# A change to a kernel

A Trainium2 kernel in Tile. Each change is traced through the code before it is run; then its result is given, and at the end why.

## The inputs

From the reference program:

~~~python
kernel_name = 'mk_macaron_d1_jaxref_r8_c379bd'
def setup_inputs(seed: int=0):
    np.random.seed(seed)
    _w = jnp.asarray
    def _L0_attn_setup():
        import jax, jax.numpy as jnp
        import numpy as np
        import math
        DIM = 128
        NUM_HEADS = 16
        HEAD_DIM = DIM // NUM_HEADS
        MAX_BIAS = 8.0
        SCALE = HEAD_DIM ** (-0.5)
        def _alibi_slopes(n):
            def pow2(n):
                start = 2.0 ** (-2.0 ** (-(math.log2(n) - 3)))
                return [start * start ** i for i in range(n)]
            if math.log2(n).is_integer():
                return pow2(n)
            c = 2 ** math.floor(math.log2(n))
            return pow2(c) + _alibi_slopes(2 * c)[0::2][:n - c]
        def _rotate_half(t):
            t1, t2 = jnp.split(t, 2, axis=-1)
            return jnp.concatenate([-t2, t1], axis=-1)
        key = jax.random.key(seed)
        k1, k2, k3, k4 = jax.random.split(key, 4)
        B, N, C = (2, 256, DIM)
        x = jax.random.normal(k1, (B, N, C), dtype=jnp.float32)
        qkv_w = jax.random.normal(k2, (3 * C, C), dtype=jnp.float32) * C ** (-0.5)
        proj_w = jax.random.normal(k3, (C, C), dtype=jnp.float32) * C ** (-0.5)
        proj_b = jax.random.normal(k4, (C,), dtype=jnp.float32) * 0.01
        slopes = jnp.asarray(np.array(_alibi_slopes(NUM_HEADS), dtype=np.float32))
        return {'x': x, 'qkv_w': qkv_w, 'proj_w': proj_w, 'proj_b': proj_b, 'slopes': slopes}
    _L0_attn_in = _L0_attn_setup()
    def _L0_ffn_setup():
        import jax, jax.numpy as jnp
        import numpy as np
        D = 128
        F = 352
        E = 8
        TOP_K = 2
        key = jax.random.key(seed)
        ks = jax.random.split(key, 6)
        std = 0.02
        x = jax.random.normal(ks[0], (2, 256, D), dtype=jnp.float32)
        router_w = jax.random.normal(ks[1], (D, E), dtype=jnp.float32) * std
        w1 = jax.random.normal(ks[2], (E, D, F), dtype=jnp.float32) * std
        v1 = jax.random.normal(ks[3], (E, D, F), dtype=jnp.float32) * std
        w2 = jax.random.normal(ks[4], (E, F, D), dtype=jnp.float32) * std
        bias = jnp.zeros((D,), dtype=jnp.float32)
        return {'x': x, 'router_w': router_w, 'w1': w1, 'v1': v1, 'w2': w2, 'bias': bias}
    _L0_ffn_in = _L0_ffn_setup()
    _d = {'L0_attn_x': _L0_attn_in['x'], 'L0_attn_qkv_w': _L0_attn_in['qkv_w'], 'L0_attn_proj_w': _L0_attn_in['proj_w'], 'L0_attn_proj_b': _L0_attn_in['proj_b'], 'L0_attn_slopes': _L0_attn_in['slopes'], 'L0_ffn_router_w': _L0_ffn_in['router_w'], 'L0_ffn_w1': _L0_ffn_in['w1'], 'L0_ffn_v1': _L0_ffn_in['v1'], 'L0_ffn_w2': _L0_ffn_in['w2'], 'L0_ffn_bias': _L0_ffn_in['bias']}
    _x0 = _d['L0_attn_x']
    _d['L0_attn_x'] = jax.random.normal(jax.random.fold_in(jax.random.key(seed), 1), (8, 256, 128), dtype=_x0.dtype)
    del _x0
    return _d
~~~

## The kernel

This version passes the check below.

~~~python
from contextlib import ExitStack
import concourse.bass as bass
import concourse.tile as tile
from concourse import mybir
from concourse.masks import make_identity
from concourse._compat import with_exitstack
F32 = mybir.dt.float32
I32 = mybir.dt.int32
AF = mybir.ActivationFunctionType
ALU = mybir.AluOpType
AX = mybir.AxisListType
P = 128
D = 128
E = 8
F = 352
FC = [(0, 128), (128, 128), (256, 96)]
NB, SEQ = 8, 256
NBLK = 4
TT = 4
TB = TT * P
H, HD = 16, 8
LN_EPS = 1e-5
LAG = 2
@with_exitstack
def tile_macaron(
    ctx: ExitStack,
    tc: tile.TileContext,
    x: bass.AP,
    qkv_wT: bass.AP,
    proj_wT: bass.AP,
    proj_b: bass.AP,
    slopes: bass.AP,
    router_w: bass.AP,
    w1: bass.AP,
    v1: bass.AP,
    w2: bass.AP,
    bias: bass.AP,
    rope: bass.AP,
    out: bass.AP,
):
    nc = tc.nc
    xf = x.rearrange("b (n p) d -> p (b n) d", p=P)
    of = out.rearrange("b (n p) d -> p (b n) d", p=P)
    const = ctx.enter_context(tc.tile_pool(name="const", bufs=1))
    res = ctx.enter_context(tc.tile_pool(name="res", bufs=1))
    work = ctx.enter_context(tc.tile_pool(name="work", bufs=2))
    PS = bass.MemoryType.PSUM
    ps_a = ctx.enter_context(tc.tile_pool(name="ps_a", bufs=4, space=PS))
    ps_b = ctx.enter_context(tc.tile_pool(name="ps_b", bufs=2, space=PS))
    ps_c = ctx.enter_context(tc.tile_pool(name="ps_c", bufs=2, space=PS))
    xs0 = []
    for b in range(NBLK):
        t = res.tile([P, TT, D], F32, tag=f"x0_{b}", name=f"x0_{b}")
        nc.sync.dma_start(t, xf[:, b * TT : (b + 1) * TT, :])
        xs0.append(t)
    rw = const.tile([P, E], F32, name="rw")
    nc.scalar.dma_start(rw, router_w)
    w1s = const.tile([P, E, F], F32, name="w1s")
    v1s = const.tile([P, E, F], F32, name="v1s")
    w2s = const.tile([P, E, len(FC), D], F32, name="w2s")
    hb = const.tile([P, D], F32, name="hb")
    pb = const.tile([P, D], F32, name="pb")
    sl = const.tile([P, H], F32, name="sl")
    for e in range(E):
        nc.sync.dma_start(w1s[:, e, :], w1[e])
        nc.scalar.dma_start(v1s[:, e, :], v1[e])
        nc.sync.dma_start(
            w2s[:, e, 0:2, :], w2[e, 0:256, :].rearrange("(c p) d -> p c d", p=P)
        )
        nc.scalar.dma_start(w2s[:96, e, 2, :], w2[e, 256:F, :])
        if e == 0:
            nc.scalar.dma_start(hb, bias.partition_broadcast(P))
    qkvT = const.tile([P, 3 * D], F32, name="qkvT")
    nc.sync.dma_start(qkvT, qkv_wT)
    pwT = const.tile([P, D], F32, name="pwT")
    nc.sync.dma_start(pwT, proj_wT)
    cs = const.tile([P, 2, 2, 2, HD], F32, name="cs")
    nc.sync.dma_start(cs, rope.rearrange("(n p) a b d -> p n a b d", p=P))
    nc.sync.dma_start(pb, proj_b.partition_broadcast(P))
    nc.sync.dma_start(sl, slopes.partition_broadcast(P))
    ident = const.tile([P, P], F32, name="ident")
    make_identity(nc, ident)
    eps = const.tile([P, 1], F32, name="eps")
    nc.vector.memset(eps, LN_EPS)
    tri = const.tile([P, E, E], F32, name="tri")
    nc.gpsimd.memset(tri, 1.0)
    nc.gpsimd.affine_select(
        out=tri, in_=tri, compare_op=ALU.is_gt, fill=0.0, base=0,
        pattern=[[1, E], [-1, E]], channel_multiplier=0,
    )
    qkpad = []
    for i in range(2):
        t = const.tile([P, 2, H, 32], F32, tag=f"qkp{i}", name=f"qkp{i}")
        nc.gpsimd.memset(t, 0.0)
        qkpad.append(t)
    alibi = const.tile([P, H, 2, SEQ], F32, name="alibi")
    def build_alibi():
        di = work.tile([P, 2, SEQ], I32, tag="di", name="di", bufs=1)
        nc.gpsimd.iota(di, pattern=[[-P, 2], [1, SEQ]], base=0, channel_multiplier=-1)
        df = work.tile([P, 2, SEQ], F32, tag="df", name="df", bufs=1)
        nc.vector.tensor_copy(df, di)
        nc.vector.tensor_scalar(df, df, 0.0, None, ALU.min)
        for h in range(H):
            nc.gpsimd.tensor_scalar(
                alibi[:, h, :, :], df, sl[:, h : h + 1], 8.0, ALU.mult, ALU.mult
            )
            yield
    def run(*gens):
        for g in gens:
            for _ in g:
                pass
    def ln_stats(xt, tag):
        st = work.tile([P, TT, 6], F32, tag="st", name=f"st_{tag}")
        mv = work.tile([P, TT, 2], F32, tag="mv", name=f"mv_{tag}", bufs=4)
        for t in range(TT):
            nc.vector.bn_stats(st[:, t, :], xt[:, t, :])
            nc.vector.bn_aggr(mv[:, t, :], st[:, t, :])
        rs = work.tile([P, TT], F32, tag="rs", name=f"rs_{tag}", bufs=4)
        nc.scalar.activation(rs, mv[:, :, 1], AF.Sqrt, bias=eps)
        return mv, rs
    def ln_apply(xt, stats, xn, xnT, tag):
        mv, rs = stats
        nc.vector.reciprocal(rs, rs)
        for t in range(TT):
            nc.vector.tensor_scalar(
                xn[:, t, :], xt[:, t, :], mv[:, t, 0:1], rs[:, t : t + 1],
                ALU.subtract, ALU.mult,
            )
        yield
        pt = ps_b.tile([P, TB], F32, tag="B", name=f"lnT_{tag}")
        for t in range(TT):
            nc.tensor.transpose(pt[:, t * P : (t + 1) * P], xn[:, t, :], ident)
        yield
        nc.scalar.copy(xnT, pt)
        yield
    def route(xnT, wt, tag):
        pl = ps_c.tile([P, TT, E], F32, tag="C", name=f"rl_{tag}")
        for t in range(TT):
            nc.tensor.matmul(pl[:, t, :], xnT[:, t * P : (t + 1) * P], rw, start=True, stop=True)
        yield
        mx = work.tile([P, TT], F32, tag="r_mx", name=f"r_mx_{tag}")
        sc = work.tile([P, TT, E], F32, tag="r_sc", name=f"r_sc_{tag}")
        sm = work.tile([P, TT], F32, tag="r_sm", name=f"r_sm_{tag}")
        full = [P, TT, E]
        nc.vector.tensor_reduce(mx, pl, AX.X, ALU.max)
        nc.vector.tensor_tensor(sc, pl, mx.unsqueeze(2).to_broadcast(full), ALU.subtract)
        nc.scalar.activation(sc, sc, AF.Exp)
        yield
        nc.vector.tensor_reduce(sm, sc, AX.X, ALU.add)
        nc.vector.reciprocal(sm, sm)
        nc.vector.tensor_tensor(sc, sc, sm.unsqueeze(2).to_broadcast(full), ALU.mult)
        yield
        quad = [P, TT, E, E]
        other = sc.unsqueeze(2).to_broadcast(quad)
        own = sc.unsqueeze(3).to_broadcast(quad)
        gt = work.tile(quad, F32, tag="r_gt", name=f"r_gt_{tag}")
        eq = work.tile(quad, F32, tag="r_eq", name=f"r_eq_{tag}")
        nc.vector.tensor_tensor(gt, other, own, ALU.is_gt)
        nc.vector.tensor_tensor(eq, other, own, ALU.is_equal)
        nc.vector.tensor_tensor(eq, eq, tri.unsqueeze(1).to_broadcast(quad), ALU.mult)
        yield
        nc.vector.tensor_tensor(gt, gt, eq, ALU.add)
        rank = work.tile(full, F32, tag="r_rank", name=f"r_rank_{tag}")
        nc.vector.tensor_reduce(rank, gt, AX.X, ALU.add)
        nc.vector.scalar_tensor_tensor(wt, rank, 1.5, sc, ALU.is_lt, ALU.mult)
        yield
    def ffn_in(i, b):
        return dict(
            xn=res.tile([P, TT, D], F32, tag=f"xn_{b}", name=f"xn{i}_{b}"),
            xnT=res.tile([P, TB], F32, tag=f"xnT_{b}", name=f"xnT{i}_{b}"),
            wt=res.tile([P, TT, E], F32, tag=f"wt_{b}", name=f"wt{i}_{b}"),
            xb=res.tile([P, TT, D], F32, tag=f"xb_{b}", name=f"xb{i}_{b}"),
        )
    def ffn_prep(i, b, xt, stats, io):
        nc.gpsimd.tensor_tensor(
            io["xb"], xt, hb.unsqueeze(1).to_broadcast([P, TT, D]), ALU.add
        )
        yield from ln_apply(xt, stats, io["xn"], io["xnT"], f"f{i}_{b}")
        yield from route(io["xnT"], io["wt"], f"f{i}_{b}")
    def scaled(i, b, e, io):
        xw = work.tile([P, TT, D], F32, tag="xw", name=f"xw{i}_{b}_{e}")
        nc.gpsimd.tensor_tensor(
            xw, io["xn"], io["wt"][:, :, e].unsqueeze(2).to_broadcast([P, TT, D]), ALU.mult
        )
        yield
        pt = ps_b.tile([P, TB], F32, tag="B", name=f"xwT{i}_{b}_{e}")
        for t in range(TT):
            nc.tensor.transpose(pt[:, t * P : (t + 1) * P], xw[:, t, :], ident)
        xwT = work.tile([P, TB], F32, tag="xwT", name=f"xwTs{i}_{b}_{e}")
        nc.scalar.copy(xwT, pt)
        yield xwT
    def ffn(i, ios, post, side):
        units = [(b, e) for b in range(NBLK) for e in range(E)]
        ahead = {}
        def start(n):
            if n < len(units):
                b, e = units[n]
                ahead[n] = scaled(i, b, e, ios[b])
                next(ahead[n])
        pend, posts, yts = [], [], {}
        def second():
            b, e, c, ht = pend.pop(0)
            n = FC[c][1]
            nc.tensor.matmul(
                yts[b], w2s[:n, e, c, :], ht[:n, :],
                start=(e == 0 and c == 0), stop=(e == E - 1 and c == len(FC) - 1),
            )
            if e == E - 1 and c == len(FC) - 1:
                posts.append(post(b, yts.pop(b)))
        start(0)
        xwT = next(ahead.pop(0))
        start(1)
        for n, (b, e) in enumerate(units):
            io = ios[b]
            nxt = None
            if e == 0:
                yts[b] = ps_c.tile([P, TB], F32, tag="C", name=f"yT{i}_{b}")
            for c, (f0, fn) in enumerate(FC):
                pg = ps_a.tile([P, TB], F32, tag="A", name=f"g{i}_{b}_{e}_{c}")
                pv = ps_a.tile([P, TB], F32, tag="A", name=f"v{i}_{b}_{e}_{c}")
                nc.tensor.matmul(
                    pg[:fn, :], w1s[:, e, f0 : f0 + fn], io["xnT"], start=True, stop=True
                )
                nc.tensor.matmul(
                    pv[:fn, :], v1s[:, e, f0 : f0 + fn], xwT, start=True, stop=True
                )
                gs = work.tile([P, TB], F32, tag="mid", name=f"gs{i}_{b}_{e}_{c}", bufs=4)
                nc.scalar.activation(gs[:fn, :], pg[:fn, :], AF.Gelu)
                ht = work.tile([P, TB], F32, tag="wide", name=f"ht{i}_{b}_{e}_{c}", bufs=9)
                nc.vector.tensor_tensor(ht[:fn, :], gs[:fn, :], pv[:fn, :], ALU.mult)
                pend.append((b, e, c, ht))
                if c == 1 and n + 1 < len(units):
                    nxt = next(ahead.pop(n + 1))
                if len(pend) > LAG:
                    second()
                for g in list(posts):
                    if next(g, "end") == "end":
                        posts.remove(g)
                side()
            start(n + 2)
            xwT = nxt
        while pend:
            second()
        run(*posts)
    def ffn_sum(i, b, yT, xb, to):
        ys = work.tile([P, TB], F32, tag="ys", name=f"ys{i}_{b}")
        nc.scalar.activation(ys, yT, AF.Copy, scale=0.5)
        yield
        pt = ps_b.tile([P, TT, D], F32, tag="B", name=f"yt{i}_{b}")
        for t in range(TT):
            nc.tensor.transpose(pt[:, t, :], ys[:, t * P : (t + 1) * P], ident)
        yield
        nc.vector.tensor_tensor(to, pt, xb, ALU.add)
        yield
    ios = [ffn_in(0, b) for b in range(NBLK)]
    nc.vector.tensor_scalar(hb, hb, 0.5, None, ALU.mult)
    stats = [ln_stats(xs0[b], f"f0_{b}") for b in range(NBLK)]
    for b in range(NBLK):
        run(ffn_prep(0, b, xs0[b], stats[b], ios[b]))
    x1b, an = {}, {}
    def post1(b, yT):
        x1 = work.tile([P, TT, D], F32, tag="x1", name=f"x1_{b}")
        yield from ffn_sum(0, b, yT, ios[b]["xb"], x1)
        x1b[b] = res.tile([P, TT, D], F32, tag=f"xb_{b}", name=f"x1b_{b}")
        an[b] = res.tile([P, TB], F32, tag=f"xnT_{b}", name=f"anT_{b}")
        nc.gpsimd.tensor_tensor(
            x1b[b], x1, pb.unsqueeze(1).to_broadcast([P, TT, D]), ALU.add
        )
        st = ln_stats(x1, f"a_{b}")
        yield
        xn = work.tile([P, TT, D], F32, tag="an", name=f"an_{b}")
        yield from ln_apply(x1, st, xn, an[b], f"a_{b}")
    seqs = {}
    def att_prep(s):
        blk, off = s // 2, (s % 2) * SEQ
        qT = work.tile([P, 4, SEQ], F32, tag="qT", name=f"qT_{s}")
        kT = work.tile([P, 4, SEQ], F32, tag="kT", name=f"kT_{s}")
        vs = work.tile([P, 2, D], F32, tag="vs", name=f"vs_{s}", bufs=3)
        seqs[s] = (qT, kT, vs)
        pads = []
        for t in range(2):
            pq = ps_c.tile([P, 3 * D], F32, tag="C", name=f"qkv_{s}_{t}")
            nc.tensor.matmul(
                pq, an[blk][:, off + t * P : off + (t + 1) * P], qkvT, start=True, stop=True
            )
            yield
            nc.scalar.copy(vs[:, t, :], pq[:, 2 * D :])
            qk = pq[:, : 2 * D].rearrange("p (a h d) -> p a h d", a=2, d=HD)
            t1 = work.tile([P, 2, H, HD], F32, tag="t1", name=f"t1_{s}_{t}")
            t2 = work.tile([P, 2, H, HD], F32, tag="t2", name=f"t2_{s}_{t}")
            def tab(i, d0, d1):
                return cs[:, t, i, :, d0:d1].unsqueeze(2).to_broadcast([P, 2, H, d1 - d0])
            h2 = HD // 2
            nc.vector.tensor_tensor(t1, qk, tab(0, 0, HD), ALU.mult)
            nc.vector.tensor_tensor(t2[:, :, :, 0:h2], qk[:, :, :, h2:HD], tab(1, 0, h2), ALU.mult)
            nc.vector.tensor_tensor(t2[:, :, :, h2:HD], qk[:, :, :, 0:h2], tab(1, h2, HD), ALU.mult)
            pad = qkpad[t]
            nc.gpsimd.tensor_tensor(pad[:, :, :, 0:HD], t1, t2, ALU.add)
            pads.append(pad)
            yield
        for a, dst in ((0, qT), (1, kT)):
            for g2 in range(2):
                pt = ps_b.tile([P, 2, SEQ], F32, tag="B", name=f"qkT_{s}_{a}_{g2}")
                for gi in range(2):
                    g = g2 * 2 + gi
                    for t in range(2):
                        nc.tensor.transpose(
                            pt[:, gi, t * P : (t + 1) * P],
                            pads[t][:, a, g * 4 : (g + 1) * 4, :].rearrange("p h d -> p (h d)"),
                            ident,
                        )
                if g2 == 0:
                    nc.scalar.copy(dst[:, 0:2, :], pt)
                else:
                    nc.vector.tensor_copy(dst[:, 2:4, :], pt)
                yield
    def scores(s, g, st):
        qT, kT, _ = seqs[s]
        ps = [
            ps_a.tile([P, 2, SEQ], F32, tag="A", name=f"s_{s}_{g}_{j}") for j in range(4)
        ]
        for qb in range(2):
            for j in range(4):
                r = slice(32 * j, 32 * j + HD)
                nc.tensor.matmul(
                    ps[j][:, qb, :], qT[r, g, qb * P : (qb + 1) * P], kT[r, g, :],
                    start=True, stop=True,
                )
        es = []
        for j in range(4):
            h = 4 * g + j
            neg = work.tile([P, 2, SEQ], F32, tag="mid", name=f"neg_{s}_{h}", bufs=4)
            ex = work.tile([P, 2, SEQ], F32, tag="wide", name=f"ex_{s}_{h}", bufs=9)
            for qb in range(2):
                nc.vector.tensor_tensor_reduce(
                    out=neg[:, qb, :], in0=ps[j][:, qb, :], in1=alibi[:, h, qb, :],
                    scale=-1.0, scalar=3.0e38, op0=ALU.add, op1=ALU.min,
                    accum_out=st["least"][:, qb, h : h + 1],
                )
                nc.scalar.activation(
                    ex[:, qb, :], neg[:, qb, :], AF.Exp,
                    bias=st["least"][:, qb, h : h + 1], scale=-1.0,
                    accum_out=st["sum"][:, qb, h : h + 1],
                )
            es.append(ex)
        return es
    def values(s, g, es, st):
        _, _, vs = seqs[s]
        if g == 0:
            st["o"] = ps_c.tile([P, 2, D], F32, tag="C", name=f"o_{s}")
        ets = []
        def tr(j):
            pt = ps_b.tile([P, 2, SEQ], F32, tag="B", name=f"eT_{s}_{g}_{j}")
            for kc in range(2):
                for qb in range(2):
                    nc.tensor.transpose(
                        pt[:, kc, qb * P : (qb + 1) * P],
                        es[j][:, qb, kc * P : (kc + 1) * P], ident,
                    )
            et = work.tile([P, 2, SEQ], F32, tag="et", name=f"et_{s}_{g}_{j}", bufs=3)
            if j == 3:
                nc.scalar.copy(et, pt)
            else:
                nc.vector.tensor_copy(et, pt)
            ets.append(et)
        def av(j):
            h = 4 * g + j
            c = slice(h * HD, (h + 1) * HD)
            for qb in range(2):
                for kc in range(2):
                    nc.tensor.matmul(
                        st["o"][:, qb, c], ets[j][:, kc, qb * P : (qb + 1) * P], vs[:, kc, c],
                        start=(kc == 0), stop=(kc == 1),
                    )
        tr(0)
        for j in range(1, 4):
            tr(j)
            av(j - 1)
        av(3)
    x2 = {}
    def att_post(s, st):
        blk, t0 = s // 2, (s % 2) * 2
        if t0 == 0:
            x2[blk] = res.tile([P, TT, D], F32, tag=f"x0_{blk}", name=f"x2_{blk}")
        rs = work.tile([P, 2, H], F32, tag="ars", name=f"ars_{s}")
        nc.vector.reciprocal(rs, st["sum"])
        o = work.tile([P, 2, D], F32, tag="o", name=f"os_{s}")
        for qb in range(2):
            nc.vector.tensor_tensor(
                o[:, qb, :].rearrange("p (h d) -> p h d", d=HD),
                st["o"][:, qb, :].rearrange("p (h d) -> p h d", d=HD),
                rs[:, qb, :].unsqueeze(2).to_broadcast([P, H, HD]), ALU.mult,
            )
        yield
        pt = ps_b.tile([P, SEQ], F32, tag="B", name=f"oT_{s}")
        for qb in range(2):
            nc.tensor.transpose(pt[:, qb * P : (qb + 1) * P], o[:, qb, :], ident)
        oT = work.tile([P, SEQ], F32, tag="oT", name=f"oTs_{s}")
        nc.scalar.copy(oT, pt)
        yield
        pp = ps_c.tile([P, 2, D], F32, tag="C", name=f"pr_{s}")
        for qb in range(2):
            nc.tensor.matmul(
                pp[:, qb, :], oT[:, qb * P : (qb + 1) * P], pwT, start=True, stop=True
            )
        nc.vector.tensor_tensor(
            x2[blk][:, t0 : t0 + 2, :], pp, x1b[blk][:, t0 : t0 + 2, :], ALU.add
        )
        yield
    ios2 = []
    def block_post(b):
        st = ln_stats(x2[b], f"f1_{b}")
        ios2.append(ffn_in(1, b))
        yield
        yield from ffn_prep(1, b, x2[b], st, ios2[b])
    alibi_gen = build_alibi()
    ffn(0, ios, post1, lambda: next(alibi_gen, None))
    run(alibi_gen)
    run(att_prep(0))
    side = []
    def advance(n):
        for _ in range(n):
            while side and next(side[0], "end") == "end":
                side.pop(0)
            if not side:
                return
    steps = [(s, g) for s in range(NB) for g in range(4)]
    pend, st = None, {}
    for s, g in steps:
        if g == 0:
            st[s] = dict(
                least=work.tile([P, 2, H], F32, tag="least", name=f"least_{s}"),
                sum=work.tile([P, 2, H], F32, tag="sum", name=f"sum_{s}"),
            )
            if s + 1 < NB:
                nxt = att_prep(s + 1)
                side.insert(0, nxt)
        es = scores(s, g, st[s])
        if pend is not None:
            ps_, pg_, pes = pend
            values(ps_, pg_, pes, st[ps_])
            if pg_ == 3:
                side.append(att_post(ps_, st[ps_]))
                if ps_ % 2 == 1:
                    side.append(block_post(ps_ // 2))
        pend = (s, g, es)
        advance(4)
        if g == 3 and s + 1 < NB:
            run(nxt)
    ps_, pg_, pes = pend
    values(ps_, pg_, pes, st[ps_])
    side.append(att_post(ps_, st[ps_]))
    side.append(block_post(ps_ // 2))
    run(*side)
    def post2(b, yT):
        y = work.tile([P, TT, D], F32, tag="y", name=f"y_{b}")
        yield from ffn_sum(1, b, yT, ios2[b]["xb"], y)
        nc.sync.dma_start(of[:, b * TT : (b + 1) * TT, :], y)
    ffn(1, ios2, post2, lambda: None)
def _rope():
    import numpy as np
    inv = (1.0 / 10000.0 ** (np.arange(0, HD, 2, dtype=np.float32) / np.float32(HD))).astype(np.float32)
    fr = (np.arange(SEQ, dtype=np.float32)[:, None] * inv[None, :]).astype(np.float64)
    sin, cos = np.sin(fr), np.cos(fr)
    cos = np.concatenate([cos, cos], axis=1)
    sin = np.concatenate([-sin, sin], axis=1)
    scale = HD ** -0.5
    table = np.stack(
        [np.stack([cos * scale, cos], axis=1), np.stack([sin * scale, sin], axis=1)], axis=1
    )
    return np.ascontiguousarray(table.astype(np.float32))
def kernel(**inputs):
    import numpy as np
    import concourse.bacc as bacc
    from concourse.bass_utils import run_bass_kernel_spmd
    nc = bacc.Bacc("TRN2", target_bir_lowering=False, num_devices=1)
    given = {k: np.asarray(v) for k, v in inputs.items()}
    laid = {
        "x": given["L0_attn_x"],
        "qkv_wT": given["L0_attn_qkv_w"].T,
        "proj_wT": given["L0_attn_proj_w"].T,
        "proj_b": given["L0_attn_proj_b"],
        "slopes": given["L0_attn_slopes"],
        "router_w": given["L0_ffn_router_w"],
        "w1": given["L0_ffn_w1"],
        "v1": given["L0_ffn_v1"],
        "w2": given["L0_ffn_w2"],
        "bias": given["L0_ffn_bias"],
        "rope": _rope(),
    }
    arrays, args = {}, []
    for name, a in laid.items():
        a = np.ascontiguousarray(a)
        arrays[f"in_{name}_dram"] = a
        args.append(
            nc.dram_tensor(
                f"in_{name}_dram", a.shape, mybir.dt.from_np(a.dtype), kind="ExternalInput"
            ).ap()
        )
    args.append(nc.dram_tensor("out_0_dram", (NB, SEQ, D), F32, kind="ExternalOutput").ap())
    with tile.TileContext(nc) as tc:
        tile_macaron(tc, *args)
    r = run_bass_kernel_spmd(nc, [arrays], core_ids=[0])
    return r.results[0]["out_0_dram"]
~~~

## The check

Each version is built for the chip and then run in the instruction-level simulator with its race detector on. The run must end, and the outputs must be finite and agree with the reference within bounds. A version can fail by a data race, a semaphore race, a deadlock, NaN or inf, wrong values, a read of memory that it has not written, or a refusal by the build. The simulator fills memory that was never written with NaN and refuses most reads of bytes that still belong to an earlier tile. Tile gives a tile its slot at its first write; tiles of one tag take their slots in the order in which the code first writes them, while other ready work may be reordered; a deadlock over slots is found when the kernel is built.

## Change 1, to the kernel above

~~~diff
--- before.py
+++ after.py
@@ -93,6 +93,12 @@
         t = const.tile([P, 2, H, 32], F32, tag=f"qkp{i}", name=f"qkp{i}")
         nc.gpsimd.memset(t, 0.0)
         qkpad.append(t)
+    vpad = []
+    for i in range(2):
+        t = const.tile([P, 2, H, 32], F32, tag=f"vp{i}", name=f"vp{i}")
+        nc.gpsimd.memset(t, 0.0)
+        nc.gpsimd.memset(t[:, :, :, HD : HD + 1], 1.0)
+        vpad.append(t)
     alibi = const.tile([P, H, 2, SEQ], F32, name="alibi")
     def build_alibi():
         di = work.tile([P, 2, SEQ], I32, tag="di", name="di", bufs=1)
@@ -255,8 +261,11 @@
     ios = [ffn_in(0, b) for b in range(NBLK)]
     nc.vector.tensor_scalar(hb, hb, 0.5, None, ALU.mult)
     stats = [ln_stats(xs0[b], f"f0_{b}") for b in range(NBLK)]
-    for b in range(NBLK):
-        run(ffn_prep(0, b, xs0[b], stats[b], ios[b]))
+    run(ffn_prep(0, 0, xs0[0], stats[0], ios[0]))
+    def beside():
+        for b in range(1, NBLK):
+            yield from ffn_prep(0, b, xs0[b], stats[b], ios[b])
+        yield from build_alibi()
     x1b, an = {}, {}
     def post1(b, yT):
         x1 = work.tile([P, TT, D], F32, tag="x1", name=f"x1_{b}")
@@ -275,7 +284,7 @@
         blk, off = s // 2, (s % 2) * SEQ
         qT = work.tile([P, 4, SEQ], F32, tag="qT", name=f"qT_{s}")
         kT = work.tile([P, 4, SEQ], F32, tag="kT", name=f"kT_{s}")
-        vs = work.tile([P, 2, D], F32, tag="vs", name=f"vs_{s}", bufs=3)
+        vs = vpad[s % 2]
         seqs[s] = (qT, kT, vs)
         pads = []
         for t in range(2):
@@ -284,7 +293,9 @@
                 pq, an[blk][:, off + t * P : off + (t + 1) * P], qkvT, start=True, stop=True
             )
             yield
-            nc.scalar.copy(vs[:, t, :], pq[:, 2 * D :])
+            nc.scalar.copy(
+                vs[:, t, :, 0:HD], pq[:, 2 * D :].rearrange("p (h d) -> p h d", d=HD)
+            )
             qk = pq[:, : 2 * D].rearrange("p (a h d) -> p a h d", a=2, d=HD)
             t1 = work.tile([P, 2, H, HD], F32, tag="t1", name=f"t1_{s}_{t}")
             t2 = work.tile([P, 2, H, HD], F32, tag="t2", name=f"t2_{s}_{t}")
@@ -340,14 +351,12 @@
                 nc.scalar.activation(
                     ex[:, qb, :], neg[:, qb, :], AF.Exp,
                     bias=st["least"][:, qb, h : h + 1], scale=-1.0,
-                    accum_out=st["sum"][:, qb, h : h + 1],
                 )
             es.append(ex)
         return es
-    def values(s, g, es, st):
+    def values(s, g, es):
         _, _, vs = seqs[s]
-        if g == 0:
-            st["o"] = ps_c.tile([P, 2, D], F32, tag="C", name=f"o_{s}")
+        po = ps_c.tile([P, SEQ], F32, tag="C", name=f"o_{s}_{g}")
         ets = []
         def tr(j):
             pt = ps_b.tile([P, 2, SEQ], F32, tag="B", name=f"eT_{s}_{g}_{j}")
@@ -365,33 +374,40 @@
             ets.append(et)
         def av(j):
             h = 4 * g + j
-            c = slice(h * HD, (h + 1) * HD)
-            for qb in range(2):
-                for kc in range(2):
-                    nc.tensor.matmul(
-                        st["o"][:, qb, c], ets[j][:, kc, qb * P : (qb + 1) * P], vs[:, kc, c],
-                        start=(kc == 0), stop=(kc == 1),
-                    )
+            for kc in range(2):
+                nc.tensor.matmul(
+                    po[32 * j : 32 * (j + 1), :], vs[:, kc, h, :], ets[j][:, kc, :],
+                    start=(kc == 0), stop=(kc == 1),
+                )
         tr(0)
         for j in range(1, 4):
             tr(j)
             av(j - 1)
         av(3)
+        oT = work.tile([P, SEQ], F32, tag="og", name=f"og_{s}_{g}")
+        nc.scalar.copy(oT, po)
+        return oT
+    def normalize(s, g, oT, st):
+        if g == 0:
+            st["o"] = work.tile([P, 2, D], F32, tag="o", name=f"os_{s}")
+        pt = ps_b.tile([P, 2, 4, 32], F32, tag="B", name=f"ogT_{s}_{g}")
+        for qb in range(2):
+            nc.tensor.transpose(
+                pt[:, qb, :, :].rearrange("p j d -> p (j d)"), oT[:, qb * P : (qb + 1) * P], ident
+            )
+        rs = work.tile([P, 2, 4], F32, tag="ars", name=f"ars_{s}_{g}")
+        nc.vector.reciprocal(rs, pt[:, :, :, HD])
+        w = 4 * HD
+        nc.vector.tensor_tensor(
+            st["o"][:, :, g * w : (g + 1) * w].rearrange("p q (j d) -> p q j d", d=HD),
+            pt[:, :, :, 0:HD], rs.unsqueeze(3).to_broadcast([P, 2, 4, HD]), ALU.mult,
+        )
     x2 = {}
     def att_post(s, st):
         blk, t0 = s // 2, (s % 2) * 2
         if t0 == 0:
             x2[blk] = res.tile([P, TT, D], F32, tag=f"x0_{blk}", name=f"x2_{blk}")
-        rs = work.tile([P, 2, H], F32, tag="ars", name=f"ars_{s}")
-        nc.vector.reciprocal(rs, st["sum"])
-        o = work.tile([P, 2, D], F32, tag="o", name=f"os_{s}")
-        for qb in range(2):
-            nc.vector.tensor_tensor(
-                o[:, qb, :].rearrange("p (h d) -> p h d", d=HD),
-                st["o"][:, qb, :].rearrange("p (h d) -> p h d", d=HD),
-                rs[:, qb, :].unsqueeze(2).to_broadcast([P, H, HD]), ALU.mult,
-            )
-        yield
+        o = st["o"]
         pt = ps_b.tile([P, SEQ], F32, tag="B", name=f"oT_{s}")
         for qb in range(2):
             nc.tensor.transpose(pt[:, qb * P : (qb + 1) * P], o[:, qb, :], ident)
@@ -413,9 +429,9 @@
         ios2.append(ffn_in(1, b))
         yield
         yield from ffn_prep(1, b, x2[b], st, ios2[b])
-    alibi_gen = build_alibi()
-    ffn(0, ios, post1, lambda: next(alibi_gen, None))
-    run(alibi_gen)
+    first = beside()
+    ffn(0, ios, post1, lambda: next(first, None))
+    run(first)
     run(att_prep(0))
     side = []
     def advance(n):
@@ -425,35 +441,38 @@
             if not side:
                 return
     steps = [(s, g) for s in range(NB) for g in range(4)]
-    pend, st = None, {}
+    pend, done, st = None, None, {}
+    def onward():
+        nonlocal done
+        if done is not None:
+            s, g = done[:2]
+            normalize(*done, st[s])
+            if g == 3:
+                side.append(att_post(s, st[s]))
+                if s % 2 == 1:
+                    side.append(block_post(s // 2))
+        done = None
+        if pend is not None:
+            s, g, es = pend
+            done = (s, g, values(s, g, es))
     for s, g in steps:
         if g == 0:
-            st[s] = dict(
-                least=work.tile([P, 2, H], F32, tag="least", name=f"least_{s}"),
-                sum=work.tile([P, 2, H], F32, tag="sum", name=f"sum_{s}"),
-            )
+            st[s] = dict(least=work.tile([P, 2, H], F32, tag="least", name=f"least_{s}"))
             if s + 1 < NB:
                 nxt = att_prep(s + 1)
                 side.insert(0, nxt)
         es = scores(s, g, st[s])
-        if pend is not None:
-            ps_, pg_, pes = pend
-            values(ps_, pg_, pes, st[ps_])
-            if pg_ == 3:
-                side.append(att_post(ps_, st[ps_]))
-                if ps_ % 2 == 1:
-                    side.append(block_post(ps_ // 2))
+        onward()
         pend = (s, g, es)
         advance(4)
         if g == 3 and s + 1 < NB:
             run(nxt)
-    ps_, pg_, pes = pend
-    values(ps_, pg_, pes, st[ps_])
-    side.append(att_post(ps_, st[ps_]))
-    side.append(block_post(ps_ // 2))
+    onward()
+    pend = None
+    onward()
     run(*side)
     def post2(b, yT):
-        y = work.tile([P, TT, D], F32, tag="y", name=f"y_{b}")
+        y = work.tile([P, TT, D], F32, tag="x1", name=f"y_{b}")
         yield from ffn_sum(1, b, yT, ios2[b]["xb"], y)
         nc.sync.dma_start(of[:, b * TT : (b + 1) * TT, :], y)
     ffn(1, ios2, post2, lambda: None)
~~~

### Trace

1. Hunks in order.
 - H1 adds const tiles `vp0`, `vp1`, [128,2,16,32] F32, 4096 B each, filled 0 with column 8 set to 1.
 - H2 preps block 0 up front; blocks 1..3 and `build_alibi` move into `beside()`.
 - H3/H4: `vs` becomes `vpad[s % 2]`; the ACT copy writes columns 0:8 of each head. Tag `vs` goes.
 - H5 drops `accum_out` from Exp and the `sum` tile.
 - H6: `values` uses a `po` [128,256] per group (tag C), four 32-row matmul groups, then a copy to new tag `og`; `normalize` transposes into tag B and writes `st["o"]`.
 - H7: `att_post` loses its division and one yield.
 - H8: the ffn side generator is `first`.
 - H9: `onward` makes a two-step-late pipeline.
 - H10: `y` moves to tag `x1`.

2. Space, in bytes per partition with 32 B padding.
 - const: rw 32, w1s 11264, v1s 11264, w2s 12288, hb/pb 1024, sl 64, qkvT 1536, pwT 512, cs 256, ident 512, eps 32, tri 256, qkp 8192, vp 8192, alibi 32768. Sum 88192.
 - res: x0, xn, xnT, xb 8192 each, wt 512. Sum 33280.
 - work: di+df 4096, st/mv/rs 192+128+128, r_* 4736, xw+xwT 8192, mid 8192, wide 18432, ys/x1/an 12288, qT+kT 16384, t1+t2 4096, least 256, et 6144, ars 64, o/oT/og 6144. Sum 89472.
 - Total 210944. The Trainium skill's SBUF page gives 224 KiB less 16 KiB, about 208 KiB. It fits by about 1,900 B; renaming `y` to `x1` makes the room.
 - PSUM: pool counts 4+2+2 are unchanged, and `po` and `ogT` take 1024 B each, inside a bank.

3. Is wt/xnT of block 1..3 written before its reader in program order? `ffn_prep` yields 3 (`ln_apply`) + 5 (`route`) = 8 times, so `wt_1`, `wt_2`, `wt_3` are written by side calls 8, 16, 24. There are three calls per unit. The first read of block 1 is `start(8)` at the end of unit 6, after call 21; block 2's is after unit 14, block 3's after unit 22. `hb` is halved before any of them. Posts start in unit 8 (LAG 2), after call 24, and `xb_0` exists for `post1` from the up-front `ffn_prep` of block 0. The call total is 96 against 24 + 16 alibi, and `run(first)` drains the rest.

4. Slots during that overlap. `rl_f0_1` (tag C) is written at call 4 and read at call 5, while yT0_0 holds the other slot; yT0_1 comes only in unit 8. `lnT` (tag B) is written at calls 2, 10, 18 and copied one call later. Between calls 10 and 11 one `xwT` is written and copied, using the second slot. The mv/rs tags have 4 slots: `a_0` waits only for f0_0, used up before `ffn`. No cycle.

5. vpad contents. The two memsets are on GpSimd over the same partitions, and Tile orders the overlapping writes. Copies touch only 0:8, so column 8 stays 1 and 9:32 stay 0. Every byte of a stationary slice `vs[:, kc, h, :]` is written.

6. Can `att_prep(s+2)` overwrite vpad[s%2] before `values(s,3)` reads it? At step (s+1,0) the generator is created, but its first `next` comes in `advance(4)`, after `onward()` has issued `values(s,3)`. The copy therefore follows the reading matmuls in program order and Tile adds the wait. Two buffers suffice. Those matmuls depend on nothing issued after the copy.

7. Matmul geometry. lhsT is [128 keys, 32], rhs [128 keys, 256 queries], out `po[32j:32j+32, :]`. Output starts 0/32/64/96 are the legal column tiles in the tensor engine page. Is one group's start flag harmful to another? The PSUM page's zero region is bank × written quadrant; each j owns one whole quadrant, and its kc=0 and kc=1 are issued before the next j's. All 128 rows are written before `nc.scalar.copy(oT, po)`.

8. Values. Row 32j+d holds Σ ex·v, and row 32j+8 holds Σ ex. The transpose gives pt[q, qb, j, d]; `pt[:, :, :, HD]` is [128,2,4], the denominator. The row maximum is subtracted, so the sum is at least about 1 and the reciprocal is finite. Output columns g*32 + j*8 + d match head 4g+j. The DVE multiply has one PSUM input, `rs` being in SBUF; shapes [P,2,4,8] agree on all three operands. GpSimd touches no PSUM here.

9. Pipeline order. Step k runs normalize(k-2) then values(k-1). The `og` tag has 2 slots, each read at the next step, before the tile after it is written. normalize(s,3) occurs at (s+1,1) and only then appends `att_post(s)`, so all four column pieces of `st["o"]` precede its read. At the end, the first `onward` normalizes (7,2) and computes values (7,3), the second normalizes (7,3) and appends att_post(7) and block_post(3), and `run(*side)` finishes. `nonlocal done` and the closure's `pend` resolve in the enclosing function.

10. Tag `o`, 2 slots: os_{s+2} is first written at (s+2,2). `att_post(s)` reads os_s at (s+1,2) or, behind a block_post remainder, in the same step number as s=2 does: (3,2), before os_4 at (4,2). Closed.

11. Does a suspended generator hold a C or B tile while `onward` wants two? `att_prep` stops at yields 4 and 8 at step ends, where pq and the B tile have been read. Step (2,2) takes 2 yields of att_post(1) and 2 of block_post (before its lnT); (2,3) takes 4 more, to the yield after Exp, where `rl` has been fully read. The remaining three run at (3,2) with att_post(2)'s first segment, which stops after its oT copy. Blocks 1 and 2 repeat this; s=7 has no att_prep and only drains sooner. No held PSUM tile crosses into `values`.

12. Dropped pieces: nothing reads `st["sum"]` or tag `vs` any longer. `y` takes an `x1` slot only after the `x1` tiles' readers of the first half; the shape is equal and the DMA out releases it.

13. Weighing: no fault was followed to a failure. The riskiest new access is the reuse of vpad by `att_prep(s+2)`, closed by `onward()` standing before `advance(4)`; the tightest figure is the roughly 1,900 B left in SBUF. The forecast is a pass.

Verdict before the run: it passes the check (chance of passing: 87 in 100).

### Result

The version passed the check.

## Why change 1 passed

A near version deadlocked:

~~~text
DeadlockException: Deadlock detected!
Tile og_2_2_2800 (needed by I-2801, InstTensorCopy from kernel.py::388) is waiting for a slot of tag 'og' of pool 'work' (bufs=2); all of that tag's slots are held by og_2_0_2595, og_2_1_2694.
Tile qkv_4_0_2897 (needed by I-2898, InstMatmult from kernel.py::292) is waiting for a slot of tag 'C' of pool 'ps_c' (bufs=2); all of that tag's slots are held by o_2_2_2763, o_2_3_2856.
Tile et_3_0_3_2982 (needed by I-2983, InstTensorCopy from kernel.py::371) is waiting for a slot of tag 'et' of pool 'work' (bufs=3); all of that tag's slots are held by et_3_0_0_2957, et_3_0_1_2964, et_3_0_2_2973.
[cut]
~~~

From that version to this one:

~~~diff
--- before.py
+++ after.py
@@ -355,5 +355,5 @@
             es.append(ex)
         return es
-    def values(s, g, es, st):
+    def values(s, g, es):
         _, _, vs = seqs[s]
         po = ps_c.tile([P, SEQ], F32, tag="C", name=f"o_{s}_{g}")
@@ -403,5 +403,4 @@
             pt[:, :, :, 0:HD], rs.unsqueeze(3).to_broadcast([P, 2, 4, HD]), ALU.mult,
         )
-        yield
     x2 = {}
     def att_post(s, st):
@@ -443,31 +442,33 @@
                 return
     steps = [(s, g) for s in range(NB) for g in range(4)]
-    pend, st = None, {}
+    pend, done, st = None, None, {}
+    def onward():
+        nonlocal done
+        if done is not None:
+            s, g = done[:2]
+            normalize(*done, st[s])
+            if g == 3:
+                side.append(att_post(s, st[s]))
+                if s % 2 == 1:
+                    side.append(block_post(s // 2))
+        done = None
+        if pend is not None:
+            s, g, es = pend
+            done = (s, g, values(s, g, es))
     for s, g in steps:
         if g == 0:
-            st[s] = dict(
-                least=work.tile([P, 2, H], F32, tag="least", name=f"least_{s}"),
-            )
+            st[s] = dict(least=work.tile([P, 2, H], F32, tag="least", name=f"least_{s}"))
             if s + 1 < NB:
                 nxt = att_prep(s + 1)
                 side.insert(0, nxt)
         es = scores(s, g, st[s])
-        if pend is not None:
-            ps_, pg_, pes = pend
-            oT = values(ps_, pg_, pes, st[ps_])
-            side.append(normalize(ps_, pg_, oT, st[ps_]))
-            if pg_ == 3:
-                side.append(att_post(ps_, st[ps_]))
-                if ps_ % 2 == 1:
-                    side.append(block_post(ps_ // 2))
+        onward()
         pend = (s, g, es)
         advance(4)
         if g == 3 and s + 1 < NB:
             run(nxt)
-    ps_, pg_, pes = pend
-    oT = values(ps_, pg_, pes, st[ps_])
-    side.append(normalize(ps_, pg_, oT, st[ps_]))
-    side.append(att_post(ps_, st[ps_]))
-    side.append(block_post(ps_ // 2))
+    onward()
+    pend = None
+    onward()
     run(*side)
     def post2(b, yT):
~~~

The riskiest place is tag `og`, with two slots. `onward()` calls `normalize(*done, st[s])` directly before `values(s, g, es)`. In code order every earlier `og` tile has therefore been read when the next is written.

The near version made `normalize` a generator and queued it with `side.append(normalize(...))`. There `normalize(2,0)` stands behind `block_post(0)`, and at step (3,0) `side.insert(0, nxt)` puts all of `att_prep(4)` ahead of it too. `advance(4)` reaches it only at (3,3).

The message matches: og_2_2 waits while og_2_0 and og_2_1 hold the slots, and qkv_4_0 waits for tag `C`, held by o_2_2 and o_2_3. o_2_2 is released by the copy into og_2_2, which needs og_2_0's reader, whose `ogT` tile follows `att_prep(4)`'s `qkT` tiles in tag `B`. Those need qkv_4_0. The tag `B` link is likely, since the printed message is cut and does not show it.

Being late alone need not deadlock, because ready work may be reordered. The deciding rule, from the check's statement and the message, is that tiles of one tag are first written in code order, so a slot's reader must not depend on a later slot of a blocked tag. The near version gave no program; a chip run of this one is not run.

The trace in hindsight. Step 9 decided it: normalize before values, each `og` tile read at the next step before the tile after it is written. Step 11 supports it by showing that no suspended generator holds a tag `C` or `B` tile into `values`. The recount gives 210944 B against about 208 KiB, 8 yields per `ffn_prep`, 96 side calls against 40, and remaining `block_post` yields of 3 at (3,2). The pass settles that the build finds space, and that the added `ffn` side work of step 4 closes no slot cycle. Step 13 ranked the vpad reuse as riskiest; the near run shows the `og` order was the tighter place.

To carry over. When work that frees a pool slot is moved into a queued generator, list what can be inserted ahead of it and check whether that needs a slot which only the delayed work would free.
